# Start-up ordering of the ScalarE pipeline against the GpSimd constant setup in the attention stage

A Trainium2 kernel in raw Bass, reviewed for correctness before it was run.

## The reference

~~~python
import numpy as np
import jax
import jax.numpy as jnp
def _softmax(x, axis=-1):
    return jax.nn.softmax(x, axis=axis)
def _gelu(x):
    return jax.nn.gelu(x, approximate=True)
def _silu(x):
    return jax.nn.silu(x)
def _sigmoid(x):
    return jax.nn.sigmoid(x)
def _layernorm(x, axis=-1, eps=1e-05):
    m = jnp.mean(x, axis=axis, keepdims=True)
    v = jnp.var(x, axis=axis, keepdims=True)
    return (x - m) / jnp.sqrt(v + eps)
def _scatter_add(tgt, idx, src, axis=0):
    return tgt.at[idx].add(src)
def _segment_sum(src, seg, n):
    return jax.ops.segment_sum(src, seg, n)
kernel_name = 'mk_xattn_ffn_d1_seqx_r8_e5087b'
def setup_inputs(seed: int=0):
    np.random.seed(seed)
    _w = jnp.asarray
    def _rec_inputs():
        import jax
        import jax.numpy as jnp
        _rk = jax.random.key(seed)
        x = 7.22e-05 + 1 * jax.random.normal(jax.random.fold_in(_rk, 1), (64, 64, 128), jnp.float32)
        _lenS = 64 - jax.random.randint(jax.random.fold_in(_rk, 7), (64,), 0, max(1, 64 // 4) + 1, jnp.int32)
        _lenS2 = 64 - jax.random.randint(jax.random.fold_in(_rk, 8), (64,), 0, max(1, 64 // 4) + 1, jnp.int32)
        _ctx_1024P = jax.random.normal(jax.random.fold_in(_rk, 11), (64, 16, 128), jnp.float32)
        _ctx_1024c = jax.random.dirichlet(jax.random.fold_in(_rk, 511), 0.3 * jnp.ones((16,), jnp.float32), (64, 64))
        _ctx_1024t = jnp.einsum('bsk,bkd->bsd', _ctx_1024c, _ctx_1024P)
        _ctx_1024t = _ctx_1024t * jax.lax.rsqrt(jnp.mean(jnp.square(_ctx_1024t)) + 1e-12) * 0.953939
        ctx_1024 = 4.13588e-05 + 0.999923 * (_ctx_1024t + 0.3 * jax.random.normal(jax.random.fold_in(_rk, 611), (64, 64, 128), jnp.float32))
        _validS = jnp.arange(64)[None, :] < _lenS[:, None]
        _validS2 = jnp.arange(64)[None, :] < _lenS2[:, None]
        _causal = jnp.tril(jnp.ones((64, 64), dtype=bool))
        mask_SxS2_bk0 = jnp.logical_not(jnp.broadcast_to(_validS2[0:1, :], (64, 64)))
        return (x, ctx_1024, mask_SxS2_bk0)
    x, ctx_1024, mask_SxS2_bk0 = _rec_inputs()
    def _L0_xattn_setup():
        import jax, jax.numpy as jnp
        import numpy as np
        B, S, DIM, H = (4, 256, 128, 16)
        HD = DIM // H
        SCALE = HD ** (-0.5)
        def _heads(x):
            b, s, _ = x.shape
            return x.reshape(b, s, H, HD).transpose(0, 2, 1, 3)
        key = jax.random.key(seed)
        ks = jax.random.split(key, 7)
        init = 0.02
        return {'query': jax.random.normal(ks[0], (B, S, DIM), dtype=jnp.float32), 'key': jax.random.normal(ks[1], (B, S, DIM), dtype=jnp.float32), 'value': jax.random.normal(ks[2], (B, S, DIM), dtype=jnp.float32), 'attn_mask': jnp.tril(jnp.ones((S, S), dtype=bool)), 'Wq': jax.random.normal(ks[3], (DIM, DIM), dtype=jnp.float32) * init, 'Wk': jax.random.normal(ks[4], (DIM, DIM), dtype=jnp.float32) * init, 'Wv': jax.random.normal(ks[5], (DIM, DIM), dtype=jnp.float32) * init, 'Wo': jax.random.normal(ks[6], (DIM, DIM), dtype=jnp.float32) * init}
    _L0_xattn_all = _L0_xattn_setup()
    _L0_xattn_in = {k: v for k, v in _L0_xattn_all.items() if k in ('Wq', 'Wk', 'Wv', 'Wo')}
    del _L0_xattn_all
    def _L0_ffn_setup():
        import jax, jax.numpy as jnp
        import numpy as np
        import math
        D_MODEL = 128
        D_FF = 512
        NUM_EXPERTS = 8
        NUM_SHARED = 1
        E_ROUTED = NUM_EXPERTS - NUM_SHARED
        TOP_K = 2
        CAP_FACTOR = 1.25
        B, S = (4, 256)
        T = B * S
        CAPACITY = math.ceil(CAP_FACTOR * T * TOP_K / E_ROUTED)
        SHARED_SCALE = 1.0
        def _layernorm(x, g, b, eps=1e-05):
            mu = jnp.mean(x, axis=-1, keepdims=True)
            var = jnp.mean((x - mu) ** 2, axis=-1, keepdims=True)
            return (x - mu) * jax.lax.rsqrt(var + eps) * g + b
        key = jax.random.key(seed)
        ks = jax.random.split(key, 10)
        s = 0.02
        return {'x': jax.random.normal(ks[0], (B, S, D_MODEL), dtype=jnp.float32), 'ln_g': jnp.ones((D_MODEL,), jnp.float32), 'ln_b': jnp.zeros((D_MODEL,), jnp.float32), 'Wr': jax.random.normal(ks[1], (D_MODEL, E_ROUTED), jnp.float32) * s, 'W1': jax.random.normal(ks[2], (E_ROUTED, D_MODEL, D_FF), jnp.float32) * s, 'W3': jax.random.normal(ks[3], (E_ROUTED, D_MODEL, D_FF), jnp.float32) * s, 'W2': jax.random.normal(ks[4], (E_ROUTED, D_FF, D_MODEL), jnp.float32) * s, 'W1s': jax.random.normal(ks[5], (D_MODEL, D_FF), jnp.float32) * s, 'W3s': jax.random.normal(ks[6], (D_MODEL, D_FF), jnp.float32) * s, 'W2s': jax.random.normal(ks[7], (D_FF, D_MODEL), jnp.float32) * s}
    _L0_ffn_all = _L0_ffn_setup()
    _L0_ffn_in = {k: v for k, v in _L0_ffn_all.items() if k in ('ln_g', 'ln_b', 'Wr', 'W1', 'W3', 'W2', 'W1s', 'W3s', 'W2s')}
    del _L0_ffn_all
    return {'x': x, 'ctx_1024': ctx_1024, 'mask_SxS2_bk0': mask_SxS2_bk0, 'L0_xattn_Wq': _L0_xattn_in['Wq'], 'L0_xattn_Wk': _L0_xattn_in['Wk'], 'L0_xattn_Wv': _L0_xattn_in['Wv'], 'L0_xattn_Wo': _L0_xattn_in['Wo'], 'L0_ffn_ln_g': _L0_ffn_in['ln_g'], 'L0_ffn_ln_b': _L0_ffn_in['ln_b'], 'L0_ffn_Wr': _L0_ffn_in['Wr'], 'L0_ffn_W1': _L0_ffn_in['W1'], 'L0_ffn_W3': _L0_ffn_in['W3'], 'L0_ffn_W2': _L0_ffn_in['W2'], 'L0_ffn_W1s': _L0_ffn_in['W1s'], 'L0_ffn_W3s': _L0_ffn_in['W3s'], 'L0_ffn_W2s': _L0_ffn_in['W2s']}
def reference(x, ctx_1024, mask_SxS2_bk0, L0_xattn_Wq, L0_xattn_Wk, L0_xattn_Wv, L0_xattn_Wo, L0_ffn_ln_g, L0_ffn_ln_b, L0_ffn_Wr, L0_ffn_W1, L0_ffn_W3, L0_ffn_W2, L0_ffn_W1s, L0_ffn_W3s, L0_ffn_W2s):
    import jax
    import jax.numpy as jnp
    def _L0_xattn_ref(query, key, value, attn_mask, Wq, Wk, Wv, Wo):
        import jax, jax.numpy as jnp
        import numpy as np
        B, S, DIM, H = (4, 256, 128, 16)
        HD = DIM // H
        SCALE = HD ** (-0.5)
        def _heads(x):
            b, s, _ = x.shape
            return x.reshape(b, s, H, HD).transpose(0, 2, 1, 3)
        q = _heads(query @ Wq.T)
        k = _heads(key @ Wk.T)
        v = _heads(value @ Wv.T)
        logits = jnp.einsum('bhqd,bhkd->bhqk', q, k) * SCALE
        mask = attn_mask[None, None, :, :]
        masked = jnp.where(mask, logits, -1000000000.0)
        weights = jax.nn.softmax(masked, axis=-1)
        weights = weights * mask.astype(weights.dtype)
        denom = jnp.maximum(weights.sum(axis=-1, keepdims=True), 1e-09)
        weights = weights / denom
        out = jnp.einsum('bhqk,bhkd->bhqd', weights, v)
        out = out.transpose(0, 2, 1, 3).reshape(query.shape[0], query.shape[1], -1)
        return out @ Wo.T
    def _L0_ffn_ref(x, ln_g, ln_b, Wr, W1, W3, W2, W1s, W3s, W2s):
        import jax, jax.numpy as jnp
        import numpy as np
        import math
        D_MODEL = 128
        D_FF = 512
        NUM_EXPERTS = 8
        NUM_SHARED = 1
        E_ROUTED = NUM_EXPERTS - NUM_SHARED
        TOP_K = 2
        CAP_FACTOR = 1.25
        B, S = (4, 256)
        T = B * S
        CAPACITY = math.ceil(CAP_FACTOR * T * TOP_K / E_ROUTED)
        SHARED_SCALE = 1.0
        def _layernorm(x, g, b, eps=1e-05):
            mu = jnp.mean(x, axis=-1, keepdims=True)
            var = jnp.mean((x - mu) ** 2, axis=-1, keepdims=True)
            return (x - mu) * jax.lax.rsqrt(var + eps) * g + b
        Bx, Sx, D = x.shape
        Tn = Bx * Sx
        h = _layernorm(x, ln_g, ln_b).reshape(Tn, D)
        logits = h @ Wr
        top_vals, top_idx = jax.lax.top_k(logits, TOP_K)
        gates = jax.nn.softmax(top_vals, axis=-1)
        idx = top_idx.T.reshape(-1)
        gat = gates.T.reshape(-1)
        tok = jnp.tile(jnp.arange(Tn), TOP_K)
        onehot = jax.nn.one_hot(idx, E_ROUTED, dtype=jnp.int32)
        pos = jnp.sum(jnp.cumsum(onehot, axis=0) * onehot, axis=-1) - 1
        keep = pos < CAPACITY
        pos_c = jnp.where(keep, pos, CAPACITY)
        xe = jnp.zeros((E_ROUTED, CAPACITY, D), h.dtype).at[idx, pos_c].set(h[tok], mode='drop')
        a = jnp.einsum('ecd,edf->ecf', xe, W1)
        b = jnp.einsum('ecd,edf->ecf', xe, W3)
        ye = jnp.einsum('ecf,efd->ecd', jax.nn.silu(a) * b, W2)
        out_slots = ye[jnp.clip(idx, 0, E_ROUTED - 1), jnp.clip(pos_c, 0, CAPACITY - 1)]
        out_slots = out_slots * (gat * keep.astype(gat.dtype))[:, None]
        routed = jnp.zeros((Tn, D), h.dtype).at[tok].add(out_slots)
        shared = jax.nn.silu(h @ W1s) * (h @ W3s) @ W2s
        out = routed + SHARED_SCALE * shared
        return out.reshape(Bx, Sx, D)
    x = x + _L0_xattn_ref(_layernorm(x, axis=-1), ctx_1024, ctx_1024, mask_SxS2_bk0, L0_xattn_Wq, L0_xattn_Wk, L0_xattn_Wv, L0_xattn_Wo)
    x = x + _L0_ffn_ref(_layernorm(x, axis=-1), L0_ffn_ln_g, L0_ffn_ln_b, L0_ffn_Wr, L0_ffn_W1, L0_ffn_W3, L0_ffn_W2, L0_ffn_W1s, L0_ffn_W3s, L0_ffn_W2s)
    return x
_drawn_inputs = setup_inputs
def setup_inputs(seed=0):
    import zlib
    import numpy as np
    out = dict(_drawn_inputs(seed))
    spreads = {'L0_ffn_ln_g': (1.0, 0.6), 'L0_ffn_ln_b': (0.0, 0.8)}
    factors = {'L0_xattn_Wq': 8.0,
     'L0_xattn_Wk': 8.0,
     'L0_ffn_Wr': 8.0,
     'L0_ffn_W1': 8.0,
     'L0_ffn_W3': 8.0,
     'L0_ffn_W2': 8.0,
     'L0_ffn_W1s': 4.363,
     'L0_ffn_W3s': 4.321,
     'L0_ffn_W2s': 4.323}
    for name, (base, spread) in spreads.items():
        noise = np.random.default_rng([zlib.crc32(name.encode()), seed]).standard_normal(out[name].shape)
        drawn = base * np.exp(spread * noise) if base else spread * noise
        out[name] = jnp.asarray(drawn.astype(out[name].dtype))
    for name, factor in factors.items():
        out[name] = (out[name] * factor).astype(out[name].dtype)
    return out
~~~

## The kernel before

This version failed with a data race:

~~~text
RaceCondition: Single-core race (core 0)
WRITE(q_masked) without proper synchronization with prior op WRITE(q_masked) which is Pool instruction #10, but this WRITE is only synchronized with Pool instructions through #7.
Prior Instruction I-166 :  PL Memset out=[dt.float16@q_masked_set:[[2048, 128], [1, 2048]]] mode=Const constant=0  update:S[pool_step]++1
Current Instruction I-1918 : ACT Activation wait:S[qk_high]>=1 out=[dt.float16@q_masked_set:[[2048, 32], [1, 128]]] in=[dt.float16@qk_parts_set:[[512, 32], [1, 128]], 0, 1, 0] func=ActivationFunctionType.Copy 
~~~

Parts that the change does not touch are left out, as marked.

~~~python
from contextlib import ExitStack
import concourse.bass as bass
from concourse import mybir
F32 = mybir.dt.float32
F16 = mybir.dt.float16
BF16 = mybir.dt.bfloat16
I32 = mybir.dt.int32
U32 = mybir.dt.uint32
U8 = mybir.dt.uint8
ALU = mybir.AluOpType
ACT = mybir.ActivationFunctionType
X = mybir.AxisListType.X
P = 128
EPS = 1e-5
CAPACITY_TOKENS = 4 * 256
TOP_K = 2
BANKS = 8
BANK = 512
def at_least(engine, semaphore, value):
    if isinstance(value, int) and value <= 0:
        return
    engine.wait_ge(semaphore, value)
# ... lines 23 to 29 left out
def xattn_moe(nc, x, ctx, mask, wq, wk, wv, wo, ln_g, ln_b, wr, w1, w3, w2, w1s, w3s, w2s, normed, out):
    B, S, D = x.shape
    T = B * S
    NT = T // P
    H = 16
    HD = D // H
    SCALE = float(HD) ** -0.5
    E, _, F = w1.shape
    FB = F // P
    CAP = -(-5 * CAPACITY_TOKENS * TOP_K // (4 * E))
    EB = -(-CAP // P)
    NB = E * EB
    G = P // 32
    J = H // G
    HH = H // 2
    CH = 4
    NC = NT // CH
# ... lines 47 to 51 left out
    with ExitStack() as stack:
        def sb(name, shape, dtype=F32):
            return stack.enter_context(nc.sbuf_tensor(name, shape, dtype))
        def sem(name):
            return stack.enter_context(nc.semaphore(name))
        bank = [stack.enter_context(nc.psum_tensor(f"bank{i}", [P, BANK], F32)) for i in range(BANKS)]
# ... lines 58 to 104 left out
        CT = TOP_K * NT
# ... lines 106 to 129 left out
        LC = 8
        VALS = 5
# ... lines 132 to 160 left out
        ctx_loaded = [sem("ctx_loaded0"), sem("ctx_loaded1")]
        pool_consts = sem("pool_consts")
        pool_step = sem("pool_step")
        dve_step = sem("dve_step")
# ... lines 165 to 219 left out
        COUNT_SLOT = 10
        TABLE_SLOT = 18
# ... lines 222 to 224 left out
        FIRST, LAST = -3, NT + 3
        LOOP_FROM, LOOP_TO = 4, NT - 4
        SPLIT = 24
# ... lines 228 to 282 left out
        def _(pool):
# ... lines 284 to 287 left out
            pool.affine_select(out=ident[:, :], in_=ident[:, :], compare_op=ALU.not_equal, fill=1.0, base=0,
                               pattern=[[-1, P]], channel_multiplier=1).then_inc(pool_consts, 1)
            const(pool.memset(v_block[:], 0.0))
            const(pool.memset(group_mask[:], 0.0))
# ... lines 292 to 296 left out
            def apart(ins):
                done[0] += 1
                ins.then_inc(pool_consts, 1)
                pool.wait_ge(pool_consts, done[0])
            for half in range(2):
                for par in range(2):
# ... lines 303 to 306 left out
            pool.affine_select(out=upto[:, :], in_=upto[:, :], compare_op=ALU.is_ge, fill=0.0, base=0,
                               pattern=[[1, P]], channel_multiplier=-1).then_inc(pool_consts, 1)
            pool.iota(j_index[:], pattern=[[1, J], [0, P]], base=0, channel_multiplier=0).then_inc(pool_consts, 1)
            pool.iota(p_index[:, :], pattern=[[0, 1]], base=0, channel_multiplier=1).then_inc(pool_consts, 1)
            pool.iota(iota_i[:, :], pattern=[[1, P]], base=0, channel_multiplier=0).then_inc(pool_consts, 1)
            pool.iota(tile_index[:, :], pattern=[[1, NT]], base=1, channel_multiplier=0).then_inc(pool_consts, 1)
            pool.memset(ones_b[:, :], 1.0).then_inc(pool_consts, 1)
            pool.memset(zeros[:, :], 0.0).then_inc(pool_consts, 1)
            pool.memset(zero_rows[:, :], 0.0).then_inc(zero_ready, 1)
            def keep_tile(n, par):
# ... lines 317 to 340 left out
        POOL_CONSTS = 1 + 8 + G + 1 + 4 + 2
        @block.tensor
        def _(pe):
            pe.wait_ge(pool_consts, 1)
            pe.wait_ge(w_loaded, 64)
            for n in range(4):
# ... lines 347 to 389 left out
                    ins = pe.transpose(bank[4 + half][:, c * P:(c + 1) * P],
                                       probs[:, par, half, c * P:(c + 1) * P], ident[:, :])
                ins.then_inc(p_transposed, 1)
            def weigh_values(n, par, half):
                at_least(pe, p_copied, n * 2 + (half + 1))
                if half == 0:
                    at_least(pe, v_placed, n * 2 + 2)
                    at_least(pe, att_ready, n)
                W = 2 * (HD + 1)
                for c in range(HH // 2):
                    pair = half * (HH // 2) + c
                    for b in range(2):
                        ins = pe.matmul(bank[6][b * S:(b + 1) * S, pair * W:(pair + 1) * W],
                                        probs_t[:, half, c, b * S:(b + 1) * S],
                                        v_block[:, par, b, pair, :, :].rearrange("p a d -> p (a d)"),
                                        start=True, stop=True)
                ins.then_inc(att_summed, 1)
            def transpose_att(n):
                at_least(pe, att_ready, n + 1)
                at_least(pe, x1_ready, n)
                pe.transpose(bank[7][:, 0:P], att[:, :, :].rearrange("p h d -> p (h d)"), ident[:, :])\
                  .then_inc(att_transposed, 1)
            def project_out(n):
                at_least(pe, att_copied, n + 1)
                pe.matmul(bank[7][:, P:2 * P], att_t[:, :], w_t[:, 3, :], start=True, stop=True)\
                  .then_inc(att_projected, 1)
            def step(i, par):
                if live(i + 1):
                    project_qk(i + 1, 1 - par)
                if live(i):
                    score(i, par, 0)
                if live(i + 2):
                    transpose_inputs(i + 2, par)
                if live(i - 1):
                    transpose_probs(i - 1, 1 - par, 0)
                if live(i - 2):
                    transpose_att(i - 2)
                if live(i - 1):
                    transpose_probs(i - 1, 1 - par, 1)
                if live(i):
                    score(i, par, 1)
                if live(i - 1):
                    weigh_values(i - 1, 1 - par, 0)
                if live(i - 2):
                    project_out(i - 2)
                if live(i - 1):
                    weigh_values(i - 1, 1 - par, 1)
                if live(i + 1):
                    project_v(i + 1, 1 - par)
            pipeline(pe, step)
            def to_hidden(c):
                pe.wait_ge(t_ready, c + 1)
                at_least(pe, h_ready, c - 1)
                for k in range(CH):
                    ins = pe.transpose(bank[5 + c % 2][:, k * P:(k + 1) * P], t_sb[:, c % 2, k, :], ident[:, :])
                ins.then_inc(t_transposed, 1)
            def route(c):
                pe.wait_ge(h_ready, c + 1)
                at_least(pe, logits_ready, c)
                for k in range(CH):
                    t = c * CH + k
                    ins = pe.matmul(bank[7][:, k * E:(k + 1) * E], h_t[:, t * P:(t + 1) * P], wr_sb[:, :],
                                    start=True, stop=True)
                ins.then_inc(routed, 1)
            def count_choices():
                pe.wait_ge(onehot_ready, 1)
                flat = one_hot_b[:, :, :].rearrange("p c e -> p (c e)")
                pe.matmul(bank[6][:, 0:CT * E], upto[:, :], flat, start=True, stop=True)
                pe.matmul(bank[7][:, 0:CT * E], ones_b[:, :], flat, start=True, stop=True).then_inc(counted, 1)
            def fill_table(part):
                pe.wait_ge(carried_ready, part + 1)
                for ct in range(part * LC, (part + 1) * LC):
                    half = ct // LC % 2
                    ins = pe.matmul(bank[6][:, 0:VALS * NB], at_lane[:, half, ct % LC, :],
                                    carried[:, half, ct % LC, :, :].rearrange("p v n -> p (v n)"),
                                    start=(ct == 0), stop=(ct == CT - 1))
                ins.then_inc(tabled, 1)
            def up(n, f, e, rhs):
                at_least(pe, gated_ready, n * FB + (f - 1))
                a, width = 2 * (f % 2), rhs.shape[1]
                pe.matmul(bank[a][:, 0:width], w1_sb[:, e, f * P:(f + 1) * P], rhs, start=True, stop=True)
                pe.matmul(bank[a + 1][:, 0:width], w3_sb[:, e, f * P:(f + 1) * P], rhs, start=True, stop=True)\
                  .then_inc(up_done, 1)
            def down(n, k, e, tiles):
                if k >= tiles:
                    return
                if k == 0:
                    pe.wait_ge(gated_ready, n * FB + FB)
                    at_least(pe, summed, min(n - 1, NC))
                    at_least(pe, ye_ready, (n - 1 - NC) * EB)
                for f in range(FB):
                    ins = pe.matmul(down_bank(n, k), gated[:, n % 2, f, k * P:(k + 1) * P],
                                    w2_sb[:, e, f, :], start=(f == 0), stop=(f == FB - 1))
                ins.then_inc(down_done, 1)
            def shared_slot(n, f):
                up(n, f, E, h_t[:, n * CH * P:(n + 1) * CH * P])
                if n:
                    down(n - 1, f, E, CH)
            to_hidden(0)
            to_hidden(1)
            pe.wait_ge(shared_loaded, 48)
            pe.wait_ge(h_ready, 1)
            for f in range(FB):
                shared_slot(0, f)
                for c in range(2 * f, 2 * f + 2):
                    route(c)
                    if c + 2 < NC:
                        to_hidden(c + 2)
            for n in range(1, NC):
                for f in range(FB):
                    slot = n * FB + f
                    shared_slot(n, f)
                    if slot == COUNT_SLOT:
                        count_choices()
                    if TABLE_SLOT <= slot < TABLE_SLOT + CT // LC:
                        fill_table(slot - TABLE_SLOT)
            def transpose_slots(e):
                pe.wait_ge(gathered[e], 16 * EB)
                at_least(pe, xe_ready, e)
                for k in range(EB):
                    ins = pe.transpose(bank[7][:, k * P:(k + 1) * P], xe[:, e * EB + k, :], ident[:, :])
                ins.then_inc(xe_transposed, 1)
            pe.wait_ge(experts_loaded, 48)
            transpose_slots(0)
            for e in range(E):
                pe.wait_ge(xe_ready, e + 1)
                for f in range(FB):
                    up(NC + e, f, e, xe_t[:, e % 2, :, :].rearrange("p k n -> p (k n)"))
                    down(NC + e - 1, f, e - 1 if e else E, EB if e else CH)
                if e + 1 < E:
                    transpose_slots(e + 1)
            for k in range(EB):
                down(NC + E - 1, k, E - 1, EB)
        @block.scalar
        def _(act):
            act.wait_ge(w_transposed, 1)
            act.activation(w_t[:, :, :], bank[0][:, :].rearrange("p (n m) -> p n m", n=4), ACT.Copy).then_inc(w_ready, 1)
            def normalise(n, par):
                if isinstance(n, int) and n == 0:
                    act.wait_ge(x_scaled, 1)
                at_least(act, xc_transposed, n - 1)
                act.activation(xn[:, par, :], x_sb[:, bass.ds(n, 1), :].rearrange("p a d -> p (a d)"), ACT.Identity,
                               scale=rstd[:, bass.ds(n, 1)], bias=shift[:, bass.ds(n, 1)]).then_inc(xn_ready, 1)
            def copy_inputs(n, par):
                at_least(act, xc_transposed, n + 1)
                act.activation(xc_t[:, par, :, :], bank[2][:, 0:2 * P].rearrange("p (a n) -> p a n", a=2), ACT.Copy)\
                   .then_inc(xc_ready, 1)
            def copy_att(n):
                at_least(act, att_transposed, n + 1)
                act.activation(att_t[:, :], bank[7][:, 0:P], ACT.Copy).then_inc(att_copied, 1)
            def copy_probs(n, half):
                at_least(act, p_transposed, n * 2 + (half + 1))
                at_least(act, att_summed, n * 2 + (half - 1))
                act.activation(probs_t[:, half, :, :], bank[4 + half][:, :].rearrange("p (c n) -> p c n", n=P), ACT.Copy)\
                   .then_inc(p_copied, 1)
            def high_parts(n):
                at_least(act, qk_projected, n + 1)
                at_least(act, qk_masked, n)
                act.activation(qk_parts[:, 0, :, :], bank[2][:, 2 * P:4 * P].rearrange("p (a n) -> p a n", a=2), ACT.Copy)\
                   .then_inc(qk_high, 1)
            def spread_q_high(n, par):
                at_least(act, scored, n * 2 - 2)
                at_least(act, qk_high, n + 1)
                for g in range(G):
                    rows = slice(g * 32, (g + 1) * 32)
                    ins = act.activation(q_masked[rows, par, 0, g, :], qk_parts[rows, 0, 0, :], ACT.Copy)
                ins.then_inc(q_high_spread, 1)
            def exponentials(n, par, half):
                at_least(act, shift_ready, n * 2 + (half + 1))
                act.activation(probs[:, par, half, :], shifted[:, half, :, :].rearrange("p h k -> p (h k)"), ACT.Exp,
                               scale=SCALE).then_inc(exp_ready, 1)
            def place_values(n, par):
                at_least(act, v_projected, n + 1)
                for half in range(2):
                    rows = slice(half * S, (half + 1) * S)
                    ins = act.activation(
                        v_block[rows, par, :, :, half, 0:HD].rearrange("p b h d -> p (b h) d"),
                        bank[3][rows, 0:2 * P].rearrange("p (h a d) -> p h a d", a=2, d=HD)[:, :, half, :], ACT.Copy)
                    ins.then_inc(v_placed, 1)
            def step(i, par):
                if live(i + 1):
                    high_parts(i + 1)
                if live(i - 1):
                    exponentials(i - 1, 1 - par, 1)
                if live(i + 1):
                    spread_q_high(i + 1, 1 - par)
                if live(i + 2):
                    copy_inputs(i + 2, par)
                if live(i - 1):
                    copy_probs(i - 1, 0)
                if live(i - 2):
                    copy_att(i - 2)
                if live(i):
                    place_values(i, par)
                if live(i - 1):
                    copy_probs(i - 1, 1)
                if live(i + 3):
                    normalise(i + 3, 1 - par)
                if live(i):
                    exponentials(i, par, 0)
            pipeline(act, step, {LOOP_FROM: lambda: act.wait_ge(x_scaled, 2)})
            def normalise_chunk(c):
                if c * CH in (0, SPLIT):
                    act.wait_ge(t_scaled, 1 + (c * CH) // SPLIT)
                at_least(act, t_transposed, c - 1)
                at_least(act, t_stored[c % 2], c // 2 * 16)
                for t in range(c * CH, (c + 1) * CH):
                    ins = act.activation(t_sb[:, c % 2, t % CH, :], x_sb[:, t, :], ACT.Identity,
                                         scale=rstd[:, t:t + 1], bias=shift[:, t:t + 1])
                ins.then_inc(t_ready, 1)
            def silu_slot(n, f, width):
                act.wait_ge(up_done, n * FB + (f + 1))
                at_least(act, gated_ready, n * FB + (f - 1))
                act.activation(silu[:, f % 2, 0:width], bank[2 * (f % 2)][:, 0:width], ACT.Silu)\
                   .then_inc(silu_ready, 1)
            normalise_chunk(0)
            normalise_chunk(1)
            normalise_chunk(2)
            for f in range(FB):
                silu_slot(0, f, CH * P)
                for c in range(2 * f + 3, min(2 * f + 5, NC)):
                    normalise_chunk(c)
            with act.Fori(1, 3, 1) as n:
                for f in range(FB):
                    silu_slot(n, f, CH * P)
            act.wait_ge(gate_exp_in, 1)
            act.activation(gate_e[:, :], gate_d[:, :], ACT.Exp).then_inc(gate_exp, 1)
            with act.Fori(3, NC, 1) as n:
                for f in range(FB):
                    silu_slot(n, f, CH * P)
            for e in range(E):
                for f in range(FB):
                    silu_slot(NC + e, f, EB * P)
        @block.vector
        def _(dve):
            chain = Chain(dve, dve_step)
            then = chain.then
            def newton_steps(out_, v, scratch, steps):
                for _ in range(steps):
                    then(dve.tensor_tensor(scratch, out_, out_, ALU.mult))
                    then(dve.scalar_tensor_tensor(out=scratch, in0=scratch, scalar=-0.5, in1=v, op0=ALU.mult, op1=ALU.mult))
                    then(dve.scalar_tensor_tensor(out=out_, in0=scratch, scalar=1.5, in1=out_, op0=ALU.add, op1=ALU.mult))
            def start_scales(tiles, factor, constant):
                even, odd = stats_all[:, tiles, 1], stats_all[:, tiles, 4]
                scratch, root = newton[:, tiles], rstd[:, tiles].bitcast(I32)
                dve.tensor_tensor(sq_sum[:, tiles], stats_all[:, tiles, 2], stats_all[:, tiles, 5], ALU.add)
                dve.tensor_tensor(mean2[:, tiles], even, odd, ALU.add)
                then(dve.tensor_tensor(scratch, even, odd, ALU.subtract))
                then(dve.tensor_tensor(scratch, scratch, scratch, ALU.mult))
                then(dve.scalar_tensor_tensor(out=sq_sum[:, tiles], in0=scratch, scalar=D / 4.0, in1=sq_sum[:, tiles],
                                              op0=ALU.mult, op1=ALU.add))
                then(dve.tensor_scalar(variance[:, tiles], sq_sum[:, tiles], factor / D, constant, ALU.mult, ALU.add))
                then(dve.tensor_scalar(root, variance[:, tiles].bitcast(I32), 1, None, ALU.logical_shift_right))
                then(dve.tensor_scalar(root, root, -1.0, float(0x5f3759df), ALU.mult, ALU.add))
            def finish_scales(tiles):
                newton_steps(rstd[:, tiles], variance[:, tiles], newton[:, tiles], 3)
                return dve.scalar_tensor_tensor(out=shift[:, tiles], in0=mean2[:, tiles], scalar=-0.5,
                                                in1=rstd[:, tiles], op0=ALU.mult, op1=ALU.mult)
            def input_stats(first, last):
                for n in range(first, last):
                    ins = dve.bn_stats(stats_all[:, n, :], x_sb[:, n, :])
                then(ins)
            Q = NT // 4
            dve.wait_ge(x_loaded[0], 16)
            input_stats(0, Q)
            start_scales(slice(0, Q), 1.0, EPS)
            finish_scales(slice(0, Q)).then_inc(x_scaled, 1)
            dve.wait_ge(pool_step, 6)
            dve.wait_ge(mask_loaded, 16 * 2)
            then(dve.tensor_scalar(mask_bias[0:S, :], mask_u8[0:S, :], -1.0, 1e9 / SCALE, ALU.add, ALU.mult))
            then(dve.tensor_reduce(row_any[:, :], mask_u8[:, :], X, ALU.max))
            dve.wait_ge(pool_consts, POOL_CONSTS)
            then(dve.tensor_copy(q_select[:, :], ident[:, 0:S]))
            then(dve.tensor_scalar(p_head[:, :], p_index[:, :], 3, J - 1, ALU.logical_shift_right, ALU.bitwise_and))
            then(dve.tensor_copy(p_head_f[:, :], p_head[:, :]))
            dve.tensor_scalar(slot_mask[:, :, :], j_index[:, :, :], p_head_f[:, 0:1], None, ALU.is_equal)\
               .then_inc(mask_ready, 1)
            dve.wait_ge(mask_ready, 1)
            def find_max(n, half):
                at_least(dve, scored, n * 2 + (half + 1))
                at_least(dve, shift_ready, n * 2 + (half - 1))
                dve.tensor_reduce(row_max[:, half, :], bank[half][:, :].rearrange("p (h k) -> p h k", k=S), X, ALU.max)\
                   .then_inc(max_ready, 1)
            def subtract_max(n, half):
                at_least(dve, max_ready, n * 2 + (half + 1))
                at_least(dve, exp_ready, n * 2 + (half - 1))
                dve.tensor_tensor(shifted[:, half, :, :], bank[half][:, :].rearrange("p (h k) -> p h k", k=S),
                                  row_max[:, half, :].unsqueeze(2).to_broadcast([P, HH, S]), ALU.subtract)\
                   .then_inc(shift_ready, 1)
            def low_parts(n):
                at_least(dve, qk_high, n + 1)
                at_least(dve, qk_masked, n)
                dve.tensor_tensor(qk_parts[:, 1, :, :], bank[2][:, 2 * P:4 * P].rearrange("p (a n) -> p a n", a=2),
                                  qk_parts[:, 0, :, :], ALU.subtract).then_inc(qk_low, 1)
            def spread_q_low(n, par):
                at_least(dve, scored, n * 2 - 2)
                at_least(dve, qk_low, n + 1)
                dve.tensor_tensor(q_masked[:, par, 1, :, :], qk_parts[:, 1, 0, :].unsqueeze(1).to_broadcast([P, G, P]),
                                  group_mask[:, :, :], ALU.mult)
            def spread_k(n, par):
                dve.tensor_tensor(k_masked[:, par, :, :, :],
                                  qk_parts[:, :, 1, :].unsqueeze(2).to_broadcast([P, 2, J, P]),
                                  slot_mask[:, :, :].unsqueeze(1).to_broadcast([P, 2, J, P]), ALU.mult)\
                   .then_inc(qk_masked, 1)
            sums = bank[6][:, 0:H * (HD + 1)].rearrange("p (h d) -> p h d", d=HD + 1)
            def read_sums(n):
                at_least(dve, att_summed, n * 2 + 2)
                at_least(dve, att_ready, n)
                dve.tensor_scalar(att_sum[:, :], sums[:, :, HD], 1e-9, None, ALU.max).then_inc(att_step, 1)
            def invert_sums(n):
                dve.wait_ge(att_step, n * 2 + 1)
                dve.reciprocal(att_inv[:, :], att_sum[:, :]).then_inc(att_step, 1)
            def divide_by_sums(n):
                dve.wait_ge(att_step, n * 2 + 2)
                dve.scalar_tensor_tensor(out=att[:, :, :], in0=sums[:, :, 0:HD], scalar=row_any[:, 0:1],
                                         in1=att_inv[:, :].unsqueeze(2).to_broadcast([P, H, HD]),
                                         op0=ALU.mult, op1=ALU.mult).then_inc(att_ready, 1)
            def add_residual(n, par):
                at_least(dve, att_projected, n + 1)
                at_least(dve, x1_kept, n - 1)
                dve.tensor_tensor(x1_now[:, par, :], x_sb[:, bass.ds(n, 1), :].rearrange("p a d -> p (a d)"),
                                  bank[7][:, P:2 * P], ALU.add).then_inc(x1_ready, 1)
            def take_stats(n, par):
                at_least(dve, x1_ready, n + 1)
                dve.bn_stats(stats_now[:, par, :], x1_now[:, par, :]).then_inc(stats_ready, 1)
            def step(i, par):
                if live(i - 3):
                    add_residual(i - 3, 1 - par)
                if live(i - 2):
                    read_sums(i - 2)
                if live(i + 1):
                    low_parts(i + 1)
                if live(i - 2):
                    invert_sums(i - 2)
                if live(i + 1):
                    spread_q_low(i + 1, 1 - par)
                if live(i - 2):
                    divide_by_sums(i - 2)
                if live(i + 1):
                    spread_k(i + 1, 1 - par)
                if live(i):
                    find_max(i, 0)
                if live(i - 3):
                    take_stats(i - 3, 1 - par)
                if live(i):
                    subtract_max(i, 0)
                    find_max(i, 1)
                    subtract_max(i, 1)
            def scale_tokens(first, last):
                dve.wait_ge(x1_kept, last)
                start_scales(slice(first, last), 1.0 + EPS, EPS * EPS)
                finish_scales(slice(first, last)).then_inc(t_scaled, 1)
            def other_stats(n):
                if n == 1:
                    dve.wait_ge(x_loaded[1], 16 * 3)
                input_stats(n * Q, (n + 1) * Q)
            others = slice(Q, NT)
            pipeline(dve, step, {-1: lambda: other_stats(1), 0: lambda: other_stats(2), 1: lambda: other_stats(3),
                                 2: lambda: start_scales(others, 1.0, EPS),
                                 3: lambda: finish_scales(others).then_inc(x_scaled, 1),
                                 NT + 1: lambda: scale_tokens(0, SPLIT)})
            scale_tokens(SPLIT, NT)
            def scale_chunk(c):
                dve.wait_ge(t_transposed, c + 1)
                dve.tensor_scalar(h_t[:, c * CH * P:(c + 1) * CH * P], bank[5 + c % 2][:, :], g_col[:, 0:1],
                                  b_col[:, 0:1], ALU.mult, ALU.add).then_inc(h_ready, 1)
            def keep_logits(c):
                dve.wait_ge(routed, c + 1)
                dve.tensor_copy(logits[:, c * CH:(c + 1) * CH, :],
                                bank[7][:, 0:CH * E].rearrange("p (k e) -> p k e", k=CH)).then_inc(logits_ready, 1)
            spread = [P, NT, E]
            def largest(c):
                source = logits
                if c:
                    then(dve.scalar_tensor_tensor(out=rest[:, :, :], in0=one_hot[:, 0:NT, :], scalar=-3e38,
                                                  in1=logits[:, :, :], op0=ALU.mult, op1=ALU.add))
                    source = rest
                then(dve.tensor_reduce(top[:, c, :], source[:, :, :], X, ALU.max))
                then(dve.tensor_tensor(eq[:, :, :], source[:, :, :], top[:, c, :].unsqueeze(2).to_broadcast(spread),
                                       ALU.is_equal))
            def choose(c):
                then(dve.tensor_tensor(eq[:, :, :], eq[:, :, :], by_index[:, :].unsqueeze(1).to_broadcast(spread), ALU.mult))
                then(dve.tensor_reduce(pick[:, :], eq[:, :, :], X, ALU.max))
                then(dve.tensor_tensor(one_hot[:, c * NT:(c + 1) * NT, :], eq[:, :, :],
                                       pick[:, :].unsqueeze(2).to_broadcast(spread), ALU.is_equal))
            def pass_choices():
                dve.tensor_copy(one_hot_b[:, :, :], one_hot[:, :, :]).then_inc(onehot_ready, 1)
                dve.tensor_tensor(gate_d[:, :], top[:, 1, :], top[:, 0, :], ALU.subtract).then_inc(gate_exp_in, 1)
            def index_tables():
                then(dve.tensor_copy(e_index[:, :], iota_i[:, 0:E]))
                then(dve.tensor_scalar(by_index[:, :], e_index[:, :], -1.0, float(E), ALU.mult, ALU.add))
                for c in range(TOP_K):
                    then(dve.tensor_copy(vals[:, c * NT:(c + 1) * NT, 0], tile_index[:, :]))
                then(dve.tensor_copy(p_index_f[:, :], p_index[:, :]))
                then(dve.tensor_copy(vals[:, :, 1], p_index_f[:, 0:1].to_broadcast([P, CT])))
                then(dve.tensor_copy(lane[:, :], iota_i[:, :]))
                then(dve.tensor_copy(blocks[:, :], iota_i[:, 0:NB]))
            def sum_tiles(experts):
                if 0 in experts:
                    dve.wait_ge(counted, 1)
                    then(dve.tensor_copy(totals[:, :, :], bank[7][:, 0:CT * E].rearrange("p (c e) -> p c e", e=E)))
# ... lines 791 to 945 left out
def kernel(x, ctx_1024, mask_SxS2_bk0, L0_xattn_Wq, L0_xattn_Wk, L0_xattn_Wv, L0_xattn_Wo, L0_ffn_ln_g, L0_ffn_ln_b,
# ... lines 947 to 955 left out
    for name, a in zip(names, given):
        a = np.ascontiguousarray(a)
        arrays[f"in_{name}"] = a
        args.append(nc.dram_tensor(f"in_{name}", a.shape, mybir.dt.from_np(a.dtype), kind="ExternalInput").ap())
    B, S, D = x.shape
    normed = nc.dram_tensor("normed", (B * S, D), F32, kind="Internal").ap()
    out = nc.dram_tensor("out_rows", (B * S + P, D), F32, kind="ExternalOutput").ap()
# ... lines 963 to 966 left out
~~~

## The change

ScalarE copies the high fp16 part of q into the diagonal blocks of `q_masked`, whose other blocks stay at the zeros that GpSimd stored at start-up. The change makes ScalarE wait, once and before its tile pipeline, until GpSimd has finished all its constants. The four block copies of the first tile are then ordered after the memset. The wait stands outside the loop, so steady-state trips cost nothing more.

~~~diff
--- before.py
+++ after.py
@@ -586,8 +586,9 @@
                 if live(i + 3):
                     normalise(i + 3, 1 - par)
                 if live(i):
                     exponentials(i, par, 0)
+            act.wait_ge(pool_consts, POOL_CONSTS)
             pipeline(act, step, {LOOP_FROM: lambda: act.wait_ge(x_scaled, 2)})
             def normalise_chunk(c):
                 if c * CH in (0, SPLIT):
                     act.wait_ge(t_scaled, 1 + (c * CH) // SPLIT)
~~~

## The check

The check is the build for the chip, then a run in the instruction-level simulator with its race detector on. The run must end, and the outputs must be finite and agree with the reference within bounds. The ways it can end:

A. it passes
B. a data race: two accesses to the same memory (SBUF, PSUM or DRAM) that nothing orders, a PSUM bank conflict among them
C. a semaphore race: a wait that different increments can meet, or an increment or clear that is not ordered with a wait and can change what the wait sees
D. deadlock or hang: instructions wait on each other for ever, whether the build finds the cycle, the simulator stops, or the run times out
E. NaN or inf turns up in an output or on the way
F. wrong values: finite, but they differ from the reference by more than the check allows
G. a read of memory that was never written or still holds another tile's data, or an access out of bounds
H. the build refuses the kernel: no space, an operand or instruction that the hardware rules do not allow, or a check of the builder such as low-precision accumulation
I. the chip stops the program with an error

## The review, before the run

**The reported pair.** The memset of `q_masked` is Pool instruction #10 and raises `pool_step`, while the new line waits on `pool_consts`. The question is whether one implies the other.

- Before the change ScalarE was ordered through Pool #7. That fits the `ident` affine_select, which PE sees through `pe.wait_ge(pool_consts, 1)`. `v_block`, `group_mask` and `q_masked` follow as #8 to #10.
- All later `pool_consts` increments come from instructions placed after the `const(...)` memsets. These are the `apart` writes, `upto`, the iotas, `ones_b` and `zeros`.
- The detector counts per engine ("through #7"), so the increment that makes the total lies well past #10.
- The `apart` writes into `v_block` and `group_mask` must themselves follow the zero memsets, so a Pool wait on `pool_step` probably stands in lines 292 to 296. That would order them without relying on in-order completion.

**Count.** `POOL_CONSTS = 1 + 8 + G + 1 + 4 + 2` with G = 4 is 20. The visible increments are ident 1, upto 1, iotas 4, and ones_b and zeros 2. The `apart` calls supply 8 + 4. The value 20 is the full total, so no subset can meet the wait. VectorE already waits for the same value.

**Deadlock.** The visible Pool constants wait only on Pool's own semaphores. ScalarE's earlier `w_t` copy is issued before the new wait, and `normalise(0)` is only delayed. The name is defined before the scalar block is traced.

**Other users of the start-up data.**
- Tile 1 writes `q_masked` after `high_parts(1)` waits `qk_masked >= 1`. That passes through VectorE, which has waited for all constants.
- `place_values(0)` writes `v_block` in step 0 after that same wait, and is now ordered directly as well.

**`q_masked` reuse.** `spread_q_high(n)` waits `scored >= 2n-2`. That is both halves of tile n-2, the last user of this `par`. VectorE writes index 1 and ScalarE index 0, so their writes are disjoint. Off-diagonal high blocks are never rewritten and keep their zeros.

**`qk_parts` reuse.**
- `spread_q_high(n)` reads part 0 after its own `qk_high >= n+1`.
- `high_parts(n+1)` overwrites part 0 after `qk_masked >= n+1`, which covers VectorE's readers.
- ScalarE's own four reads come before `copy_inputs(n+1)` in the same step. PE should wait for that copy's `xc_ready` before `project_qk(n+1)`, and `high_parts(n+1)` waits for that projection.

**Pipeline cycle.** In step i, ScalarE waits for `score(i-1, 1)`. PE reaches it after `transpose_probs(i-2, 1)`, which needs `exponentials(i-2, 1)` from ScalarE step i-1. That is already issued. `score(i-1)` needs `q_high_spread` for tile i-1 from ScalarE step i-2. No cycle appears.

**Layout and numerics.** The block at rows 32g..32g+31, index g, matches `group_mask`, and `slot_mask` then selects head 4g + j. The fp16-to-fp16 Copy is exact. `row_any` clears the output when the mask is all false. The access patterns (2048 elements per partition, 32 by 128 blocks at partitions 0/32/64/96) already built.

**PSUM bank 2.** `copy_inputs(i+2)` reads the same bank as VectorE's `low_parts(i+1)`. The Trainium skill's PSUM page says that even two reads of one bank and quadrant collide. Safety depends on `transpose_inputs` waiting for `qk_low`, in lines left out. This change does not alter that order.

**Least trusted place.** PE's wait in `score` is in lines 347 to 389, left out. `q_high_spread` is raised by ScalarE, but no visible line waits on it. `qk_masked` alone would not tell PE that the diagonal blocks are written. The earlier run stopped at tile 0's spread, before any score, so that run says nothing about it. A semaphore with no other evident purpose is most likely consumed there.

Chances: A 0.79, B 0.11, C 0.01, D 0.03, E 0.01, F 0.03, G 0.01, H 0.01, I 0.00.

Forecast: A

## The result

The version passed the check.

## Why

**What failed before.** The reported write was ScalarE's copy into `q_masked` with `wait:S[qk_high]>=1`. In `spread_q_high(n)` the wait `at_least(act, qk_high, n + 1)` gives n = 0, so this was tile 0. Its other wait, `at_least(act, scored, n * 2 - 2)`, has the value -2, and `at_least` returns without a wait for values of 0 or less. Nothing on that path came after the memset, Pool instruction #10. ScalarE was ordered only through #7, which fits the chain from `pe.wait_ge(pool_consts, 1)` to `act.wait_ge(w_transposed, 1)`.

**What the new wait does.** `act.wait_ge(pool_consts, POOL_CONSTS)` stands before `pipeline(act, step, ...)`, hence before step -1, which issues `spread_q_high(0)`. `POOL_CONSTS = 1 + 8 + G + 1 + 4 + 2` is 20 with G = 4.

The memset itself raises `pool_step`, not `pool_consts`. The wait covers it because increments late in the Pool stream, such as `pool.memset(zeros[:, :], 0.0).then_inc(pool_consts, 1)`, come after it. The detector describes the order as a prefix of Pool's instructions ("through #7"), and the pass shows that the prefix now reaches #10. Whether an explicit Pool wait on `pool_step` in the omitted lines also carries this is not shown.

**Why later tiles were already safe.** `high_parts(1)` has `at_least(act, qk_masked, n)` with n = 1. VectorE raises `qk_masked` in `spread_k`, after its own `dve.wait_ge(pool_consts, POOL_CONSTS)`. So tile 1's spread, and `place_values(0)` in step 0 after it, had an indirect order behind the constants. Tile 0's spread is ScalarE's `q_masked` write without that path; VectorE's own first write comes after its direct wait.

**Count and progress.** Eight increments are visible: `ident`, `upto`, four iotas, `ones_b` and `zeros`. The other twelve lie in omitted lines. That 20 is reached is settled by the run ending. Pool's visible constants wait only on Pool's own semaphore, so the new wait closes no cycle in the lines shown; the `w_t` copy, which the projections also need, is issued before it.

**Reuse.** `scored >= 2n - 2` means that both halves of tile n - 2, the last user of the same `par`, are done. ScalarE writes index 0 of the part dimension and VectorE index 1, so the two spreads do not overlap. `high_parts` overwrites `qk_parts` only after `qk_masked` reaches n.

**Slips that would break it (not run).**
- A wait for `pool_consts >= 1` would add nothing if #7 is the `ident` instruction, and the same race should return.
- Placing the wait in the `LOOP_FROM` hook, at step 4, would come after tile 0's spread.
- A value above the true number of increments would hold ScalarE for ever.

**Not settled.** The lines in which PE's `score` waits for the spread, and in which `transpose_inputs` is ordered against VectorE's read of bank 2, are left out. The pass shows that the detector found no unordered access there, not which line provides the order.

## On a chip

The Trainium skill's GPSIMD page says that consecutive Pool instructions are no barrier between the eight Q7 cores, and that an instruction's own completion semaphore is what a consumer can rely on. Here the memset's own semaphore is `pool_step`, and ScalarE waits on later instructions' `pool_consts`, so the order on a chip rests on each core finishing its earlier share first or on a Pool wait in lines not shown. No chip run is shown.

## The review in hindsight

The forecast was right. The deciding step was to see that the memset and the new wait use different semaphores and to ask "whether one implies the other", then to place the increments that complete the 20 after instruction #10. Tracing tile 1 through `qk_masked` also showed that later tiles already had an indirect order; that one wait before the pipeline is enough follows from ScalarE's program order.

One flaw is real but small. "The `apart` calls supply 8 + 4. The value 20 is the full total" takes the twelve unseen increments from the formula being checked, so it could not have exposed a wrong formula. VectorE's wait on the same name was weak support too: the earlier run stopped at tile 0's spread and does not show that 20 had been reached. The count deserved to be marked as inferred.

The least trusted place, PE's wait in `score`, was a fair choice since its lines are left out. The pass removes the doubt for the simulator.

## What to carry to other kernels

When a buffer is zeroed once at start-up and then partly rewritten in a pipeline, trace the first trip separately: waits of the form `n * 2 - 2` vanish there, and the order that later trips inherit from another engine may not exist yet. When the added wait is on a different semaphore from the one the reported compute instruction raises, check that at least one of the increments needed to reach its value is on a compute instruction or drain that comes after that instruction in the same engine's stream, or on any engine's instruction that comes behind a wait or drain covering it, and what on a chip makes its completion imply that the reported instruction has completed. Then count that the value is reachable, and confirm that the wait stands before the first use and after whatever it would otherwise hold up.
